# A change to a kernel

A Trainium2 kernel in raw Bass. Each change is traced through the code before it is run; then its result is given, and at the end why.

## The inputs

From the reference program:

~~~python
kernel_name = 'mk_seq_preln_d1_jaxref_r4_95ad8f'
~~~

The reference program's inputs, by name, type and shape:

~~~text
L0_attn_hidden_states: float32 [1, 2048, 512]
L0_attn_Wq: float32 [512, 512]
L0_attn_Wk: float32 [512, 512]
L0_attn_Wv: float32 [512, 512]
L0_attn_Wb: float32 [512, 8]
L0_attn_conv_q: float32 [512, 4]
L0_attn_conv_k: float32 [512, 4]
L0_attn_conv_v: float32 [512, 4]
L0_attn_norm_w: float32 [64]
L0_attn_Wo: float32 [512, 512]
L0_ffn_gate_w: float32 [16, 512]
L0_ffn_expert_up_w: float32 [16, 704, 512]
L0_ffn_expert_down_w: float32 [16, 512, 352]
L0_ffn_shared_up_w: float32 [1408, 512]
L0_ffn_shared_down_w: float32 [512, 704]
~~~

## The kernel

This version passes the check below. Parts that the changes do not touch are left out, as marked.

~~~python
from contextlib import ExitStack
import concourse.bass as bass
from concourse import mybir
F32 = mybir.dt.float32
I32 = mybir.dt.int32
ALU = mybir.AluOpType
ACT = mybir.ActivationFunctionType
AX = mybir.AxisListType
P = 128
T, D = 2048, 512
H, DH = 8, 64
NT = T // P
DC = D // P
# ... lines 14 to 18 left out
I = 352
# ... lines 20 to 31 left out
PAIRS = NT // 2
PW = 2 * P
C = 64
HB = C // 2
SLOTS = 6
# ... lines 37 to 39 left out
FRONT_W = DC * D * 3 + 3 * DC * (HALO + PW) + 2 * D + 2 * DC * PW + ACC_RING * PW + DC * PW + 2 * HB * HB
# ... lines 41 to 55 left out
FUSED = 10
# ... lines 57 to 63 left out
def fill_slot(u, s):
    return SLOTS * (u - FILL_AT[0]) + s - FILL_AT[1]
# ... lines 66 to 154 left out
def least(eng, sem, n):
    if n > 0:
        eng.wait_ge(sem, n)
def attention(nc, es, x_d, wq_d, wk_d, wv_d, wb_d, cq_d, ck_d, cv_d, nw_d, wo_d, gw_d, shu_d, shd_d, region, wsh,
# ... lines 159 to 178 left out
    xnT = [carve(DC, PW) for _ in range(2)]
    xin = [carve(D) for _ in range(2)]
    assert taken[0] >= SHARED_W
    raw = carve(3 * DC, HALO + PW)
    acc = [carve(PW) for _ in range(ACC_RING)]
    vT = carve(DC, PW)
# ... lines 185 to 192 left out
    kq = [sb(f"kq{i}", [P, 2 * DC, PW]) for i in range(KQ_RING)]
# ... lines 194 to 203 left out
    acc = acc + [sb(f"acc_more{i}", [P, PW])[:, :] for i in range(ACC_MORE)]
# ... lines 205 to 210 left out
    Rs, Us, S = sb("Rs", [P, D]), sb("Us", [P, D]), sb("S", [P, HH * DH])
# ... lines 212 to 219 left out
    def bank(name, n=1):
        return es.enter_context(nc.psum_tensor(name, [P, n, D], F32))
    pProj, pS, pT0, pT1, pG, pC = bank("pProj"), bank("pS"), bank("pT0"), bank("pT1"), bank("pG", 2), bank("pC", 2)
# ... lines 223 to 233 left out
    (s_st1, s_r1, s_xn, s_xTp, s_xnT, s_bp, s_th, s_proj, s_raw, s_halo, s_conv, s_silu, s_ktp, s_ktc, s_ksq, s_kss,
     s_qtp, s_qsq, s_qss, s_vtp, s_vh, s_coef, s_qe, s_G, s_N, s_Pp, s_PT, s_I, s_Wp, s_W, s_Xp, s_X, s_TT,
     s_Rp, s_R, s_Up, s_U, s_Op, s_O, s_Sp, s_S, s_osq, s_so, s_on, s_oTp, s_oT, s_yp, s_x2, s_st2, s_r2, s_x2n,
     s_x2Tp, s_x2g, s_lgp, s_lg, s_QS, s_hb, s_ske, s_ng, c_dve, c_pool, c_conv) = (sem(n) for n in (
         "ln1_stats", "ln1_rstd", "xn_ready", "xnT_psum", "xnT_ready", "beta_psum", "tanh_done", "proj_psum", "raw_ready",
         "halo_ready", "conv_done", "silu_done", "k_tok_psum", "k_tok_ready", "k_squared", "k_sums",
# ... lines 240 to 243 left out
         "x2nT_psum", "x2nT_ready", "logit_psum", "logits_ready", "QS_psum", "beta_halves", "k_sums_eps", "ng_ready", "dve_chain", "pool_chain", "conv_chain"))
    def pair_ok(p):
        return 0 <= p < PAIRS
    def opening(u, s):
        return SLOTS * (u + 6) + s
    def place(p, i):
        if p >= 2:
            return 3 * DC * p + i
        return DC * p + i if i < DC else 2 * DC * (p + 1) + i - DC
    def chunk(n):
        if n >= 6 * DC:
            return divmod(n, 3 * DC)
        if n < 2 * DC:
            return divmod(n, DC)
        p, i = divmod(n - 2 * DC, 2 * DC)
        return p, i + DC
# ... lines 260 to 265 stand in the diff
        return 0 <= t < NT
    def capped(t):
        return max(0, min(t, NT))
    def tok(t, c=None):
# ... lines 270 to 276 stand in the diff
        return slice(n * w, n * w + w)
    def by_head(ap):
        return ap.rearrange("p (h d) -> p h d", d=DH)
    def by_half(ap):
        return ap.rearrange("p (n f d) -> p f n d", f=2, d=DH)
    def half_major(ap):
        return ap.rearrange("p (f n d) -> p f n d", f=2, d=DH)
    def two_banks(ps, rows=slice(0, P)):
        return ps[rows, :, 0:HH * DH].rearrange("p f (n d) -> p f n d", d=DH)
    def heads_of(ap, t, w=DH):
        one = ap[:, H * (t % 2):H * (t % 2) + H]
        return one.rearrange("p (n f) -> p f n", f=2).unsqueeze(3).to_broadcast([P, 2, HH, w])
    def quads(ap):
        return ap.rearrange("p (c n) -> p c n", n=P)
    def block_rows(ap, b):
# ... lines 292 to 295 left out
    with nc.Block() as block:
        @block.sync
        def _(sp):
# ... lines 299 to 353 left out
            def zero_rows():
                if zeroed[0] < NQ:
# ... lines 356 to 370 left out
            for u in range(FIRST, LAST):
                even = u % 2 == 0
                for s in range(SLOTS):
                    if s == 0:
                        p = (u + 8) // 2
                        if even and pair_ok(p) and p > 0:
# ... lines 377 to 381 left out
                        if tile_ok(u - 2):
# ... lines 383 to 385 left out
                    if s == 4 and not even and u > -3 and tile_ok(u + 5) and not late_gram(u):
                        store_gram(u + 5)
                    if s == 5 and not even and u > -3 and tile_ok(u + 6) and not late_gram(u):
                        load_lanes(u + 5)
                        store_gram(u + 6)
                    if s == 0 and even and u >= 0 and tile_ok(u + 5) and not late_gram(u - 1):
                        load_lanes(u + 5)
                    if late_gram(u - 1) and s in (0, 4):
                        store_gram(u + 4 + s // 4)
                    if late_gram(u - 1) and s in (2, 5):
# ... lines 396 to 413 left out
                    if s == 2 and tile_ok(u - 2):
# ... lines 415 to 419 left out
                    if s == 3 and tile_ok(u):
# ... lines 421 to 423 left out
                    if s >= 4 and u % 4 == 3 and tile_ok(u + 1) and u + 1 > 0:
# ... lines 425 to 433 left out
                    if u == 10 and s == 3:
                        sp.wait_ge(s_proj, 3 * DC * PAIRS)
                        sp.wait_ge(s_bp, PAIRS)
                        sp.wait_ge(s_xTp, NT)
                        load_shared_up(0)
                    if u == 10 and s == 5:
                        sp.wait_ge(s_silu, 3 * DC * PAIRS)
# ... lines 441 to 463 left out
            assert zeroed[0] == NQ
# ... lines 465 to 467 left out
        def _(pool):
# ... lines 469 to 497 left out
            def halo(p, part):
# ... lines 499 to 501 left out
                pool.tensor_copy(raw[:, sec, 0:HALO], raw[:, sec, PW:PW + HALO]).then_inc(s_halo, 1)
# ... lines 503 to 515 left out
            def scale_inverse(t):
                if t < FUSED:
# ... lines 518 to 541 left out
            for u in range(FIRST, LAST):
                even = u % 2 == 0
                for s in range(SLOTS):
                    if s == 0:
                        if tile_ok(u):
                            scale_inverse(u)
                        if tile_ok(u - 2):
                            rstd2(u - 2)
                        if not even and pair_ok((u + 7) // 2) and u != -5:
                            rstd1((u + 7) // 2)
                    if s == 1 and tile_ok(u - 1):
# ... lines 553 to 563 left out
                    if s == 0 and not even and pair_ok((u + 5) // 2) and u != -3:
                        beta_halves((u + 5) // 2)
                    if s == (4 if late_gram(u) else 2) and not even and pair_ok((u + 5) // 2) and u != -3:
# ... lines 567 to 569 left out
                    if s == (3 if (u + 4) // 2 in LATE else 2) and even and pair_ok((u + 6) // 2) and u + 6 > 2:
                        halo((u + 6) // 2, 2)
                    if s == 4 and even and pair_ok((u + 4) // 2) and u != -4 and u + 4 < NT - 2 and (u + 4) // 2 not in LATE:
# ... lines 573 to 575 left out
                    if s == 3 and u + 3 == NT - 2:
                        q_coefs(PAIRS - 1)
                    if s == 5 and not even and pair_ok((u + 7) // 2) and u + 7 > 2:
# ... lines 579 to 582 left out
        def _(act):
# ... lines 584 to 602 left out
            def scale_blocks(t):
# ... lines 604 to 606 left out
                for f in range(2):
                    for n in range(HH):
                        h = H * (t % 2) + 2 * n + f
                        ins = act.activation(NP[t % NP_RING][:, cols(HH * f + n)], pG[:, f, cols(n)], ACT.Copy,
# ... lines 611 to 616 left out
            def raw_copy(g):
# ... lines 618 to 624 left out
                act.activation(raw[:, at, HALO:], proj_bank(g), ACT.Copy).then_inc(s_raw, 1)
                act.activation(acc[g % len(acc)], proj_bank(g), ACT.Copy, scale=cw[:, at, TAPS - 1:TAPS])\
                   .then_inc(s_raw, 1)
# ... lines 628 to 637 left out
            def k_rows(t):
                act.wait_ge(s_ktp, t + 1)
                least(act, s_Sp, 2 * (t - KT_RING) + 2)
                if t in (2, 3):
                    act.wait_ge(s_kss, t - 1)
                else:
                    least(act, s_qss, t - 1)
                act.activation(ktok[t % KT_RING][:, :], pT0[:, 0, :], ACT.Copy).then_inc(s_ktc, 1)
                act.activation(sq[t % 2][:, :], pT0[:, 0, :], ACT.Square).then_inc(s_ksq, 1)
# ... lines 647 to 652 left out
            def w_copy(t):
                act.wait_ge(s_Wp, t + 1)
                least(act, s_Xp, t)
                for c in range(2):
                    r = slice(C * c, C * c + HB)
                    act.activation(Wt[r, :], pT1[r, 0, 0:H * HB], ACT.Copy).then_inc(s_W, 1)
            def x_copy(t):
                act.wait_ge(s_Xp, t + 1)
                for c in range(2):
                    r = slice(C * c, C * c + HB)
                    act.activation(TT[t % TT_RING][r, :].rearrange("p (g n) -> p g n", n=C)[:, :, HB:C],
                                   pT1[r, 0, 0:H * HB].rearrange("p (g n) -> p g n", n=HB), ACT.Copy).then_inc(s_X, 1)
            def u_copy(t, c):
# ... lines 666 to 668 left out
                act.activation(Us[r, :].rearrange("p (f m) -> p f m", f=2), pC[r, :, 0:HH * DH], ACT.Copy).then_inc(s_U, 1)
# ... lines 670 to 672 left out
            def o_copy(t, c):
# ... lines 674 to 676 left out
                act.activation(by_half(osb[t % 2][r, :]), two_banks(pC, r), ACT.Copy).then_inc(s_O, 1)
# ... lines 678 to 696 left out
            def shared_silu(n):
# ... lines 698 to 702 left out
                act.activation(ssg[n % 2][0:m, :], (pProj if n % UNITS else pT0)[0:m, 0, :], ACT.Silu).then_inc(s_ssg, 1)
            def exps(i):
                lo, n = ROUTES[i][:2]
                act.wait_ge(route["s_z"], i + 1)
                z = route["z"][:, lo:lo + n, :]
                act.activation(z, z, ACT.Exp).then_inc(route["s_e"], 1)
                act.activation(th[:, :], zeros[:, 0:2 * H], ACT.Silu)
            act.wait_ge(s_S0, 1)
            act.wait_ge(s_const, 5)
            act.activation(th[:, :], zeros[:, 0:2 * H], ACT.Silu)
            for u in range(FIRST, LAST):
                even = u % 2 == 0
                pk = (u + 6) // 2
                old = (u + 4) // 2
                new = (u + 7) // 2
                for s in range(SLOTS):
                    if tile_ok(u) and s in (2, 5):
# ... lines 720 to 725 stand in the diff
                        raw_copy(3 * DC * ((u + 5) // 2) + SLOTS + s)
                    if u + 4 == NT - 2 and s < 2:
                        raw_copy(3 * DC * old + SLOTS + 4 + s)
                    if tile_ok(u) and s in (1, 4):
                        u_copy(u, s // 3)
                    if tile_ok(u) and s == 4:
                        o_copy(u, 0)
# ... lines 733 to 741 stand in the diff
                    if opening(u, s) in (2, 3):
                        xnT_copy(opening(u, s))
                    if opening(u, s) == 9:
                        tanh(1)
                    if opening(u, s) in (10, 11):
                        k_rows(opening(u, s) - 8)
                    if opening(u, s) in (14, 15):
                        scale_v(opening(u, s) - 14)
                    if opening(u, s) in (28, 29):
                        scale_v(opening(u, s) - 26)
                    if opening(u, s) in (18, 19):
                        q_squares(opening(u, s) - 18)
                    if even and old in LATE and s in (1, 2, 3):
                        silu(3 * DC * old + 4 + 2 * s)
                        silu(3 * DC * old + 5 + 2 * s)
                    if even and s == (4 if old == PAIRS - 1 else 1) and pair_ok(old) and old not in LATE:
                        silu(3 * DC * old + 10)
                        silu(3 * DC * old + 11)
                    if even and s in (2, 3) and old == 1:
                        q_squares(s)
                    if even and s in ((4, 5) if old in LATE else (3, 5)) and pair_ok(pk):
                        for g in range(2):
                            silu(3 * DC * pk + (0 if s < 5 else 2) + g)
                    if not even and s in (1, 3, 5) and pair_ok((u + 5) // 2) and (u + 5) // 2 not in LATE:
                        for g in range(2):
                            silu(3 * DC * ((u + 5) // 2) + 3 + s + g)
                    if not even and s == 5 and (u + 5) // 2 in LATE:
                        for g in range(2):
                            silu(3 * DC * ((u + 5) // 2) + DC + g)
                    if even and s in ((4, 5) if old in LATE else (2, 3)) and pair_ok(old) and 1 < old < PAIRS - 1:
                        q_squares(2 * old + s % 2)
                    if s == 5 and u + 4 == NT - 2:
# ... lines 774 to 781 stand in the diff
                        if s in (3, 4):
                            xnT_copy(2 * new + s - 3)
                    if s == 0 and tile_ok(u - 1):
                        o_square(u - 1)
                    if s == 1 and tile_ok(u - 2):
                        make_x2n(u - 2)
                    if s == 2 and tile_ok(u - 2):
# ... lines 789 to 796 stand in the diff
        @block.tensor
        def _(pe):
            def turn(bank_, src, done):
                for c in range(DC):
                    mm = pe.transpose(bank_[:, 0, cols(c, P)], src(c), ident[:, :])
                mm.then_inc(done, 1)
            def xT(t):
                p = t // 2
                pe.wait_ge(s_xn, t + 1)
                if t == 2:
                    pe.wait_ge(s_th, 1)
                elif t % 2 == 0:
                    least(pe, s_ksq, 2 * p)
                    if t == 4:
                        pe.wait_ge(s_qsq, 2)
                else:
                    pe.wait_ge(s_xnT, t)
                turn(pT0, lambda c: xin[t % 2][:, cols(c, P)], s_xTp)
            def betas(p):
                pe.wait_ge(s_xnT, 2 * p + 2)
                if p == 0:
                    pe.wait_ge(s_wload, 4 * 16)
                if p == 1:
                    pe.wait_ge(s_ksq, 2)
                for h in range(2):
                    for k in range(DC):
                        for c in range(2):
                            mm = pe.matmul(pT0[cols(c, C), 0, H * h:H * h + H], xnT[p % 2][:, k, tok(h, c)], wb[:, k, :],
                                           start=(k == 0), stop=(k == DC - 1))
                mm.then_inc(s_bp, 1)
            def project(g):
                p, i = chunk(g)
                w = (1, 2, 0)[i // DC]
                if i == 0:
# ... lines 831 to 837 stand in the diff
                mm.then_inc(s_proj, 1)
            def kT(t):
                p = t // 2
                pe.wait_ge(s_silu, place(p, DC - 1) + 1)
                if t % 2 == 0:
                    pe.wait_ge(s_th, p + 1)
                    if p == 0:
                        pe.wait_ge(s_xnT, 4)
                    if p >= 2:
                        pe.wait_ge(s_vh, 2 * p)
                    if p - 1 in LATE:
                        pe.wait_ge(s_qsq, 2 * p)
                else:
                    pe.wait_ge(s_ksq, t)
                turn(pT0, lambda m: kq[p % KQ_RING][:, m, tok(t)], s_ktp)
            def qT(t):
# ... lines 854 to 861 left out
                if t % 2 == 0:
                    pe.wait_ge(s_th, min(p + 2, PAIRS))
# ... lines 864 to 867 left out
            def vT_turn(t):
# ... lines 869 to 871 left out
                elif t == NT - 2:
                    pe.wait_ge(s_silu, place(PAIRS - 1, 2 * DC - 1) + 1)
# ... lines 874 to 883 left out
            def gram(t, u):
                p = t // 2
                least(pe, s_N, t)
                if t % 2 == 0 or late_gram(u - 1):
                    least(pe, s_PT, capped(u + 2))
                for n in range(HH):
                    for c in range(2):
                        for f in range(2):
                            kk = kq[p % KQ_RING][half(f), n, tok(t, c)]
                            mm = pe.matmul(pG[cols(c, C), f, cols(n)], kk, kk, start=True, stop=True)
                mm.then_inc(s_G, 1)
            def scores_wait(t):
                least(pe, s_N, capped(t + 5 if t % 2 and not late_gram(t - 2) else t + 4))
            def score(t, n, f, c):
                p = t // 2
                return pe.matmul(pG[cols(c, C), f, cols(n)], kq[p % KQ_RING][half(f), n, tok(t, c)],
                                 kq[p % KQ_RING][half(f), DC + n, tok(t, c)], start=True, stop=True)
            def scores(t):
                scores_wait(t)
# ... lines 903 to 907 left out
            def merge_w(t):
                pe.wait_ge(s_tl[t % TT_RING], 32 * (t // TT_RING + 1))
                least(pe, s_x2, t - 1)
                for g in range(H):
                    for c in range(2):
                        lo = slice(C * c + HB, C * c + C)
                        mm = pe.matmul(pT1[C * c:C * c + HB, 0, cols(g, HB)], NP[t % NP_RING][lo, g * C:g * C + HB],
                                       TT[t % TT_RING][lo, g * C + HB:g * C + C], start=True, stop=True)
                mm.then_inc(s_Wp, 1)
            def merge_x(t):
                pe.wait_ge(s_tt[t % TT_RING], 64 * (t // TT_RING + 1))
                pe.wait_ge(s_W, 2 * t + 2)
                for g in range(H):
                    for c in range(2):
                        up = slice(C * c, C * c + HB)
                        mm = pe.matmul(pT1[up, 0, cols(g, HB)], NP[t % NP_RING][up, g * C:g * C + HB],
                                       Wt[up, cols(g, HB)], start=True, stop=True)
                mm.then_inc(s_Xp, 1)
            def hop_r(t, c):
                least(pe, s_S, 2 * t + c)
                if t == 0:
                    pe.wait_ge(s_raw, 2 * EARLY)
# ... lines 930 to 933 left out
                for n in range(HH):
                    for f in range(2):
                        r_mm = pe.matmul(pC[cols(c, C), f, cols(n)], kq[t // 2 % KQ_RING][half(f), n, tok(t, c)],
# ... lines 937 to 949 left out
            def score_product(t, c, n, f):
                r, g = cols(c, C), HH * f + n
                return pe.matmul(pC[r, f, cols(n)], PT[t % 2][r, cols(g)], Us[r, cols(g)], start=False, stop=True,
                                 skip_group_check=True)
            def wait_scores(t, c):
                pe.wait_ge(s_PT, t + 1)
                pe.wait_ge(s_U, 2 * t + c + 1)
                pe.wait_ge(s_QS, 2 * t + c + 1)
            def hop_u(t, c):
                if t < FUSED:
# ... lines 960 to 966 left out
                for n in range(HH):
                    for f in range(2):
                        g = HH * f + n
                        u_mm = pe.matmul(pC[r, f, cols(n)], TT[t % TT_RING][r, cols(g)], Rs[r, cols(g)], start=True, stop=True)
# ... lines 971 to 976 left out
            def hop_o(t, c):
                pe.wait_ge(s_ktc, t + 1)
                pe.wait_ge(s_U, 2 * t + c + 1)
                r = cols(c, C)
                for n in range(HH):
                    for f in range(2):
                        mm = pe.matmul(pC[r, f, cols(n)], kq[t // 2 % KQ_RING][half(f), DC + n, tok(t, c)],
                                       S[half(f), cols(n)], start=(n == 0), stop=False, skip_group_check=True)
                mm.then_inc(s_QS, 1)
                for n in range(HH):
                    for f in range(2):
                        mm = pe.matmul(pS[half(f), 0, cols(n)], ktok[t % KT_RING][r, cols(2 * n + f)],
                                       Us[r, cols(HH * f + n)], start=False, stop=False, skip_group_check=True)
                mm.then_inc(s_Sp, 1)
            def hop_u_and_scores(t):
                if t < FUSED:
                    pe.wait_ge(s_TT, t + 1)
                else:
                    pe.wait_ge(s_X, 2 * t + 2)
                pe.wait_ge(s_R, 2 * t + 1)
                scores_wait(t + 1)
                r = cols(0, C)
                for n in range(HH):
                    for f, between in ((0, ((1, 1), (0, 0), (1, 0))), (1, ((0, 1),))):
                        g = HH * f + n
                        u_mm = pe.matmul(pC[r, f, cols(n)], TT[t % TT_RING][r, cols(g)], Rs[r, cols(g)], start=True, stop=True)
                        if (n, f) == (HH - 1, 1):
                            u_mm.then_inc(s_Up, 1)
                        for sf, sc in between:
                            s_mm = score(t + 1, n, sf, sc)
                s_mm.then_inc(s_Pp, 1)
            def oT_turn(t):
                pe.wait_ge(s_on, t + 1)
                least(pe, s_x2g, t)
                turn(pT1, lambda c: osb[t % 2][:, cols(c, P)], s_oTp)
            def out_proj(t):
                pe.wait_ge(s_oT, t + 1)
                if t == 0:
                    pe.wait_ge(s_wos, DC)
# ... lines 1016 to 1042 left out
            def shared_gate(n, k):
                gr, c = divmod(n, UNITS)
                if k == 0:
                    if n == 1:
                        pe.wait_ge(s_raw, 2 * 3 * DC * PAIRS)
# ... lines 1048 to 1051 left out
                mm = pe.matmul(pProj[:, 0, :], wsh["up"][:, k, at:at + P], xg[gr % 2][:, k, :],
# ... lines 1053 to 1064 left out
            def shared_down(j, c):
                i = j % TPG
                mm = pe.matmul((pProj, pT0)[j % 2][:, 0, :], sa[:, c, P * i:P * i + P], wsh["down"][:, c, :],
# ... lines 1068 to 1070 left out
            def shared_down_edge(j):
# ... lines 1072 to 1079 left out
                pe.matmul((pProj, pT0)[j % 2][:, 0, :], sa[rows, 0, P * i:P * i + P], wsh["down"][rows, 0, :],
# ... lines 1081 to 1103 left out
                mm = pe.matmul(pS[:, 0, cols(i % 2, P)], zeros[:, 0:P], zeros[:, 0:P], start=(i == 0), stop=False,
                               skip_group_check=True)
            mm.then_inc(s_zS, 1)
            for u in range(FIRST, LAST):
                even = u % 2 == 0
                pk = (u + 6) // 2
                pq = (u + 5) // 2
                old = (u + 4) // 2
                new = (u + 7) // 2
                for s in range(SLOTS):
                    if tile_ok(u) and s in (0, 3):
                        hop_r(u, s // 3)
                    if (u, s) == (NT, 0):
                        last_scores()
                    if tile_ok(u) and s in (2, 5):
# ... lines 1119 to 1124 stand in the diff
                        project(3 * DC * pq + SLOTS + s)
                    if old == PAIRS - 1 and even and s < 2:
                        project(3 * DC * old + SLOTS + 4 + s)
                    if s == 1 and tile_ok(u) and tile_ok(u + 1):
                        hop_u_and_scores(u)
                    elif tile_ok(u) and s in (1, 4):
                        hop_u(u, s // 3)
                    if opening(u, s) in (2, 3):
                        xT(opening(u, s))
                    if opening(u, s) in (1, 9):
                        betas(opening(u, s) // 9)
                    if opening(u, s) in (10, 11):
                        kT(opening(u, s) - 8)
                    if opening(u, s) in (9, 11, 13, 15):
                        gram((opening(u, s) - 9) // 2, u)
                    if opening(u, s) in (14, 15):
                        vT_turn(opening(u, s) - 14)
# ... lines 1142 to 1160 stand in the diff
                        if even and pair_ok(old) and 0 < old < PAIRS - 1:
                            (vT_turn if old in LATE else qT)(2 * old)
                        if even and old == PAIRS - 1:
                            vT_turn(2 * old)
                        if not even and pair_ok(pq) and pq >= 2 and not late_gram(u):
                            gram(2 * pq, u)
                        if late_gram(u - 1):
                            gram(u + 5, u)
                    if s == 3:
                        if tile_ok(u - 1):
                            oT_turn(u - 1)
                        if even and pair_ok(old) and 0 < old < PAIRS - 1:
                            (vT_turn if old in LATE else qT)(2 * old + 1)
                        if even and old == PAIRS - 1:
                            vT_turn(2 * old + 1)
                        if not even and pair_ok(new) and new != 1:
                            xT(2 * new)
                    if s == 4:
                        if tile_ok(u - 1):
                            out_proj(u - 1)
                        if even and pair_ok(old) and 0 < old < PAIRS - 1:
                            (qT if old in LATE else vT_turn)(2 * old)
                        if not even and pair_ok(new) and new != 1:
                            xT(2 * new + 1)
# ... lines 1185 to 1196 stand in the diff
        @block.vector
        def _(dve):
            links, convs = [0], [0]
            def link(ins):
                ins.then_inc(c_dve, 1)
                links[0] += 1
            def linked():
                dve.wait_ge(c_dve, links[0])
            def ln1_stats(p):
                least(dve, s_r1, p)
                for i in range(2):
                    dve.wait_ge(s_xl[i], 16 * (p + 1))
                    link(dve.bn_stats(st1[:, i, :], xin[i][:, :]))
                linked()
                for i in range(2):
                    dve.bn_aggr(mv1[:, i, :], st1[:, i, :]).then_inc(s_st1, 1)
            def conv(g):
                dve.wait_ge(s_raw, 2 * (g + 2))
                if g == 0:
                    dve.wait_ge(s_wload, 4 * 16)
                for j in range(TAPS - 1):
                    if j:
                        dve.wait_ge(c_conv, convs[0])
                    for h in range(2):
                        i = chunk(g + h)[1]
                        at = DC * (1, 2, 0)[i // DC] + i % DC
                        ins = dve.scalar_tensor_tensor(out=acc[(g + h) % len(acc)], in0=raw[:, at, j:j + PW],
# ... lines 1224 to 1230 left out
            def k_sums(t):
                dve.wait_ge(s_ksq, t + 1)
                least(dve, s_ske, t // 2)
                dve.tensor_reduce(sk[:, cols(t % 2, H)], by_head(sq[t % 2][:, :]), AX.X, ALU.add).then_inc(s_kss, 1)
# ... lines 1235 to 1258 left out
            def scale_gram(t):
# ... lines 1260 to 1264 left out
                dve.tensor_tensor(half_major(NP[t % NP_RING][:, :]), two_banks(pG), heads_of(ng[t // 2 % 4], t), ALU.mult)\
                   .then_inc(s_N, 1)
            def mask_scores(t):
                dve.wait_ge(s_Pp, t + 1)
                least(dve, s_Op, 2 * t - 2)
                dve.tensor_tensor(half_major(PT[t % 2][:, :]), two_banks(pG),
                                  causal[:, :].unsqueeze(1).unsqueeze(1).to_broadcast([P, 2, HH, C]), ALU.mult)\
                   .then_inc(s_PT, 1)
            def residual(t, c):
# ... lines 1274 to 1277 left out
                dve.tensor_tensor(half_major(Rs[r, :]), two_banks(pC, r), by_half(vh[t % VH_RING][r, :]), ALU.subtract)\
# ... lines 1279 to 1409 left out
            def shared_gated(n):
# ... lines 1411 to 1413 left out
                if n == 0:
                    dve.wait_ge(s_vtp, NT)
                    dve.wait_ge(s_silu, 3 * DC * PAIRS)
# ... lines 1417 to 1426 left out
            def shared_sums(j):
                dve.wait_ge(s_shl[j % 2], 16 * (j // 2 + 1))
                dve.wait_ge(s_sdn, j + 1)
                dve.tensor_tensor(sq[j % 2][:, :], sq[j % 2][:, :], (pProj, pT0)[j % 2][:, 0, :], ALU.add).then_inc(s_sacc, 1)
# ... lines 1431 to 1448 left out
            for u in range(FIRST, LAST):
                even = u % 2 == 0
                pk = (u + 6) // 2
                pq = (u + 5) // 2
                old = (u + 4) // 2
                g0 = 3 * DC * (pk if even else pq)
                for s in range(SLOTS):
                    if s in (0, 3) and tile_ok(u):
                        residual(u, s // 3)
                    if s == 2 and tile_ok(u) and tile_ok(u + 1):
                        mask_scores(u + 1)
                    if s == 0 and FUSED <= u < NT:
                        scaled_x(u)
                    if even and pair_ok(old):
# ... lines 1463 to 1465 left out
                        if s == 0 and old < PAIRS - 1 and old not in LATE:
# ... lines 1467 to 1473 left out
                        if s in (3, 4) and 0 < old < PAIRS - 1 and old not in LATE:
                            q_sums(2 * old + s - 3)
                        if s == 1 and old == PAIRS - 1:
                            inverse(NT // 4 - 1, 0)
                        if s == 2 and old == PAIRS - 1:
                            inverse(NT // 4 - 1, 1)
                            make_v(2 * old)
                        if s == 3 and old == PAIRS - 1:
                            make_v(2 * old + 1)
                            conv(3 * DC * old + 10)
                        if s == 5 and old == PAIRS - 1:
                            inverse(NT // 4 - 1, 4)
                        if s == (4 if old == 1 else 5) and 0 < old < PAIRS - 1 and old not in LATE:
# ... lines 1487 to 1489 left out
                    if not even and s == 0 and pair_ok((u + 3) // 2) and 2 < u + 3 < NT - 2 and (u + 3) // 2 not in LATE:
# ... lines 1491 to 1495 left out
                    if (u, s) == (FIRST, SLOTS - 1):
# ... lines 1497 to 1500 left out
                        ln1_stats(1)
                    if opening(u, s) in (11, 12):
                        k_sums(opening(u, s) - 9)
                        if opening(u, s) == 12:
                            coefs(1)
                    if opening(u, s) in (14, 16):
                        scale_gram((opening(u, s) - 10) // 2)
                    if opening(u, s) in (14, 15):
                        make_v(opening(u, s) - 14)
                    if opening(u, s) in (19, 20):
                        q_sums(opening(u, s) - 19)
                    if s == 3 and late_gram(u - 1):
                        scale_gram(u + 5)
                    if s == 1 and tile_ok(u - 1):
                        o_sums(u - 1)
# ... lines 1516 to 1524 stand in the diff
                            k_sums(2 * pq + 1)
                            coefs(pq)
                        if s == 4 and pq == 0:
                            scale_gram(0)
                        if s in (3, 5) and pq > 1 and not late_gram(u):
                            scale_gram(2 * pq + s // 4)
                        if s == 5 and late_gram(u):
                            scale_gram(2 * pq)
                        if s in (0, 2, 4) and pq not in LATE:
                            conv(g0 + 4 + s)
                        if s == 4 and pq in LATE:
                            conv(g0 + 4)
                    if s == 1 and tile_ok(u - 3):
                        logits(u - 3)
                    if s == 1 and u == -1:
                        mask_scores(0)
                    if s == 5 and tile_ok(u - 1) and u - 1 != NT - 7:
                        make_x2(u - 1)
                    if s == 5 and even and pair_ok(pk + 1) and pk + 1 > 1:
                        ln1_stats(pk + 1)
# ... lines 1545 to 1558 left out
                    for lo, n, at_u, at_s in ROUTES:
                        part = SLOTS * (u - at_u) + s - at_s
# ... lines 1561 to 1568 left out
NF = K * T // P
NM = E // 2
NQ = NF + NM
# ... lines 1572 to 1574 left out
RING, AHEAD = 4, 2
# ... lines 1576 to 1583 left out
assert sorted(block_of(q) for q in range(NQ)) == list(range(NQ))
assert all(q <= i + (i + 3) // 8 <= q + 1 for q in range(NQ) if not is_mixed(q) for i in [block_of(q)])
# ... lines 1586 to 1597 left out
    both = part(2 * TPG * E * E)
    pa, pb = both[:, 0:TPG * E * E], both[:, TPG * E * E:]
    cmp_ = part(NT, E)
    before, ones = part(P), part(P)
# ... lines 1602 to 1759 left out
def experts(nc, es, wex_d, xs_d, acc_d, x2n_d, xT_d, lg, pos, lists, region, wsh, route, sh, out):
# ... lines 1761 to 1774 left out
    xs = [xg[0][:, i, :] for i in range(RING)]
# ... lines 1776 to 1778 left out
    y = [xg[1][:, i, :] for i in range(RING)]
    mt = [sb(f"mt{i}", [P, RW - D]) for i in range(RING)]
    wq, ix = [sb(f"wq{i}", [P, 1]) for i in range(RING)], [sb(f"ix{i}", [P, 1], I32) for i in range(RING)]
# ... lines 1782 to 1784 left out
    pG, pU = [bank(f"pG{i}") for i in range(2)], [bank(f"pU{i}") for i in range(2)]
    pD = [bank(f"pD{i}") for i in range(TPG)]
    pYq = pD[2]
    pA, pYlast = [pG[1], pU[1], pD[3]], pD[1]
# ... lines 1789 to 1793 left out
    s_xl, s_ml = [sem(f"slots_loaded{i}") for i in range(RING)], [sem(f"slot_meta{i}") for i in range(RING)]
# ... lines 1795 to 1801 left out
    def run_slots(eng, body):
        for q in range(NQ + 1):
# ... lines 1804 to 1806 left out
    def last(q):
        return q >= NQ - 1
    def end(q):
        return q == NQ
# ... lines 1811 to 1819 left out
    def attention_stored(eng):
# ... lines 1821 to 1825 left out
        eng.wait_ge(s_zeroed, 16 * NQ)
    with nc.Block() as block:
        @block.sync
        def _(sp):
# ... lines 1830 to 1857 left out
            for s in range(NS, E):
                sp.wait_ge(s_w, 16 * LOADS * s)
                done = sp.value_load(lists["until"][0:1, s - NS:s - NS + 1], min_val=1, max_val=NQ)
# ... lines 1861 to 1866 left out
            sp.wait_ge(s_add, 16 * adds_before(NQ))
        @block.gpsimd
        def _(pool):
# ... lines 1870 to 1890 left out
            def body(q, par):
# ... lines 1892 to 1895 left out
                for h in range(2 if is_mixed(q - 1) else 1):
                    to = ixm[h] if is_mixed(q - 1) else ix[(q - 1) % RING]
                    least(pool, s_add, 16 * (adds_before(q - 1) + h))
                    pool.indirect_dma_start(out=flat, out_offset=bass.IndirectOffsetOnAxis(ap=to[:, 0:1], axis=0),
                                            in_=y[(q - 1) % RING][:, :], in_offset=None, bounds_check=T - 1, oob_is_err=False,
# ... lines 1901 to 1903 left out
        def _(act):
            def silu(n):
# ... lines 1906 to 1908 left out
                act.activation(ssg[n % 2][0:m, :], (pG if n % UNITS else pU)[n % 2][0:m, :], ACT.Silu).then_inc(s_ssg, 1)
# ... lines 1910 to 1914 left out
            def load_rows(q):
                least(act, s_xT, q - RING + 1)
                for b in range(BLOCKS):
                    act.dma_start(xs[q % RING][B * b:B * b + B, :].rearrange("p (a c) -> p a c", a=BLOCKS),
                                  xv[block_of(q)][:, :, P * b:P * b + P]).then_inc(s_xl[q % RING], 16)
            def load_meta(q):
                least(act, s_ex, q - RING + 1)
                act.dma_start(mt[q % RING][:, :], mv[block_of(q)][:, D:RW]).then_inc(s_ml[q % RING], 16)
# ... lines 1923 to 1925 left out
                    if begin <= q < begin + DC + len(IC):
                        return m, q - begin
                return None
            def load_mixed(m, part):
                for piece in range(PIECES * part, min(PIECES * part + PIECES, 2 * (DC + len(IC)))):
                    h, c = piece % 2, piece // 2
                    n, at, width = (P, 2 * I * c, 2 * I) if c < DC else (IC[c - DC], UPW + D * (c - DC), D)
                    rows = weights_from(act, "mixed", 2 * m + h)
                    act.dma_start(wm[0:n, h, at:at + width], rows[0:n, at:at + width]).then_inc(s_wm if c < DC else s_wmd, 16)
            def body(q, par):
                if first(q):
                    for i in range(2):
                        act.wait_ge(s_scat[i], 16 * NT * K // 2)
                    load_rows(0)
                    load_meta(0)
# ... lines 1941 to 1950 stand in the diff
                    act.activation(g[:, :], pG[0][:, 0:I], ACT.Silu).then_inc(s_g, 1)
                if q == NQ - 1:
                    act.wait_ge(s_yp, NQ - 2)
                    for c in (0, 2):
                        act.wait_ge(s_lap, c + 1)
                        act.activation(aT[par][0:IC[c], c, :], pA[c][0:IC[c], 0:P], ACT.Copy).then_inc(s_laT, 1)
                if not first(q):
                    act.wait_ge(s_yp, q)
                    act.wait_ge(s_ex, q)
# ... lines 1960 to 1965 stand in the diff
                    load_mixed(*part_of(q))
            route_act(act)
            for n in range(EARLY_UNITS, NG * UNITS):
                silu(n)
                if n in BY_POOL:
                    up_copy(n)
            run_slots(act, body)
        @block.vector
        def _(dve):
            def gated(n):
                c = n % UNITS
                dve.wait_ge(s_ssg, n + 1)
                if c:
                    dve.wait_ge(s_sup, ups_until(n))
                    dve.tensor_tensor(sa[:, c, :], ssg[n % 2][:, :], pU[n % 2][:, :], ALU.mult).then_inc(s_sa, 1)
# ... lines 1981 to 1991 left out
            def turn_rows(q, par):
                dve.wait_ge(s_xl[q % RING], 64 * (q // RING + 1))
                least(dve, s_up, q - 1)
                dve.transpose(xsT[par][:, :, :].rearrange("p k (a i) -> p a k i", a=BLOCKS),
                              xs[q % RING][:, :].rearrange("p (a k j) -> p a k j", a=BLOCKS, k=DC)).then_inc(s_xT, 1)
# ... lines 1997 to 2006 left out
            def take_meta(q):
                r = q % RING
# ... lines 2009 to 2014 left out
                dve.wait_ge(s_ml[r], 16 * (q // RING + 1))
                least(dve, s_y, q - RING + 1)
                least(dve, s_add, 16 * adds_before(q - RING + 1))
# ... lines 2018 to 2027 left out
            def body(q, par):
                if not last(q):
                    turn_rows(q + 1, 1 - par)
                if not end(q):
# ... lines 2032 to 2035 left out
                    if q == NQ - 1:
                        dve.wait_ge(s_yp, NQ - 2)
# ... lines 2038 to 2057 left out
        def _(pe):
            def up(n):
# ... lines 2060 to 2069 left out
                for p, at, done in ((pG[n % 2], P * (2 * c - 1), s_sgp), (pU[n % 2], P * 2 * c, s_sup)):
# ... lines 2071 to 2096 left out
            def project(out, rows, q, weights, at):
                if is_mixed(q):
                    for k in range(DC):
                        for h in range(2):
                            half = slice(HR * h, HR * h + HR)
                            mm = pe.matmul(out[half, 0:I], rows[:, k, half], wm[:, h, 2 * I * k + at:2 * I * k + at + I],
                                           start=(k == 0), stop=(k == DC - 1))
                    return mm
                for k in range(DC):
                    mm = pe.matmul(out[:, 0:I], rows[:, k, :], w[:, bass.ds(weights[0], 1), 2 * I * k + at:2 * I * k + at + I],
                                   start=(k == 0), stop=(k == DC - 1))
                return mm
# ... lines 2109 to 2119 left out
            def turn_last():
                pe.wait_ge(s_eye, 2)
                pe.wait_ge(s_a, NQ)
                for c in range(3):
                    pe.transpose(pA[c][0:IC[c], 0:P], a[:, P * c:P * c + IC[c]], eye[:, :]).then_inc(s_lap, 1)
            def body(q, par):
                if not end(q):
# ... lines 2127 to 2133 left out
                    project(pG[0], xsT[par], q, weights, 0).then_inc(s_gp, 1)
                if not first(q):
                    before = None if is_mixed(q - 1) else weights_of(q - 1)
                if not end(q):
                    least(pe, s_a, q)
                    project(pU[0], xsT[par], q, weights, I).then_inc(s_up, 1)
                if not first(q):
# ... lines 2141 to 2149 left out
                    for c in range(3):
                        if q == NQ - 1 and c == 2:
# ... lines 2152 to 2165 left out
def program(nc, x, wq, wk, wv, wb, cq, ck, cv, nw, wo, gw, wex, shu, shd, out):
    with ExitStack() as es:
# ... lines 2168 to 2171 left out
        xs_d = nc.dram_tensor("slot_rows", (NQ * P, RW), F32, kind="Internal").ap()
# ... lines 2173 to 2235 left out
~~~

## The check

Each version is built for the chip and then run in the instruction-level simulator with its race detector on. The run must end, and the outputs must be finite and agree with the reference within bounds. A version can fail by a data race, a semaphore race, a deadlock, NaN or inf, wrong values, a read of memory that it has not written, or a refusal by the build. The simulator fills memory that was never written with NaN and refuses most reads of bytes that still belong to an earlier tile.

## Change 1, to the kernel above

~~~diff
--- before.py
+++ after.py
@@ -260,6 +260,8 @@
     EARLY = 9 * DC
     INVERT = 21
     ROUTES = ((0, NT - 2 * TPG, NT - TPG, 2), (NT - 2 * TPG, TPG, NT - TPG + 2, 2))
+    def late_turn(u):
+        return 2 if u > 0 else 1
     def late_gram(u):
         return u % 4 == 3 and 0 < u < NT - 8
     def tile_ok(t):
@@ -270,7 +272,9 @@
         lo = P * (t % 2) + (0 if c is None else C * c)
         return slice(lo, lo + (P if c is None else C))
     def proj_bank(g):
-        return pC[:, 0, 0:PW] if g < EARLY and g % 2 else pProj[:, 0, 0:PW]
+        if g < EARLY:
+            return pC[:, 0, 0:PW] if g % 2 else pProj[:, 0, 0:PW]
+        return pProj[:, 0, PW * (g % 2):PW * (g % 2) + PW]
     def half(f):
         return slice(DH * f, DH * f + DH)
     def cols(n, w=DH):
@@ -720,6 +724,8 @@
                         s_copy(u, s // 3)
                     if tile_ok(u - 1) and s == 0:
                         o_copy(u - 1, 1)
+                    if tile_ok(u) and s == 0 and u < FUSED:
+                        x_copy(u)
                     if even and pair_ok(pk):
                         raw_copy(3 * DC * pk + s)
                     if not even and pair_ok((u + 5) // 2) and not (u + 5 == NT - 2 and s >= 4):
@@ -733,9 +739,9 @@
                     for n in range(EARLY_UNITS):
                         if fill_slot(u, s) == event_slot(gate_end(n)):
                             shared_silu(n)
-                    if tile_ok(u) and s == 0 and u < FUSED:
-                        x_copy(u)
-                    if even and s == (0 if pk else 1) and pair_ok(pk) and pk != 1:
+                    if s == 5 and tile_ok(u + 1):
+                        w_copy(u + 1)
+                    if even and s == 1 and pair_ok(pk) and pk != 1:
                         tanh(pk)
                     if opening(u, s) in (1, 2):
                         make_xn(opening(u, s) + 1)
@@ -774,8 +780,8 @@
                         q_squares(NT - 2)
                     if s == 0 and u + 3 == NT - 2:
                         q_squares(NT - 1)
-                    if not even and pair_ok((u + 5) // 2) and s in (0, 1) and u != -3:
-                        k_rows(u + 5 + s)
+                    if not even and pair_ok((u + 5) // 2) and s in (0, late_turn(u)) and u != -3:
+                        k_rows(u + 5 + (s > 0))
                     if not even and pair_ok(new) and new != 1:
                         if s in (1, 2):
                             make_xn(2 * new + s - 1)
@@ -789,8 +795,6 @@
                         x2T_copy(u - 2)
                     if s == 3 and tile_ok(u - 1):
                         oT_copy(u - 1)
-                    if s == 5 and tile_ok(u + 1):
-                        w_copy(u + 1)
                     for i, (lo, n, at_u, at_s) in enumerate(ROUTES):
                         if (u, s) == (at_u, at_s):
                             exps(i)
@@ -831,7 +835,7 @@
                     pe.wait_ge(s_xnT, 2 * p + 2)
                 if p == 0 and i % DC == 0:
                     pe.wait_ge(s_w3[w], 16)
-                least(pe, s_raw, 2 * g if g >= EARLY else 2 * g - 2)
+                least(pe, s_raw, 2 * g - 2)
                 for k in range(DC):
                     mm = pe.matmul(proj_bank(g), w3[:, w, k, cols(i % DC, P)], xnT[p % 2][:, k, :],
                                    start=(k == 0), stop=(k == DC - 1))
@@ -1119,6 +1123,8 @@
                         hop_o(u, s // 3)
                     if s == 1 and u == -1:
                         scores(0)
+                    if s == 0 and tile_ok(u):
+                        merge_x(u)
                     if even and pair_ok(pk):
                         project(3 * DC * pk + s)
                     if not even and pair_ok(pq) and not (pq == PAIRS - 1 and s >= 4):
@@ -1142,19 +1148,17 @@
                     if opening(u, s) in (18, 19):
                         qT(opening(u, s) - 18)
                     if s == 0:
-                        if tile_ok(u):
-                            merge_x(u)
                         if u + 3 == NT - 2:
                             qT(NT - 1)
-                        if even and pair_ok(pk) and pk > 1:
-                            betas(pk)
                         if not even and pair_ok(pq) and pq != 1:
                             kT(2 * pq)
                     if s == 1:
-                        if not even and pair_ok(pq) and pq != 1:
-                            kT(2 * pq + 1)
                         if tile_ok(u - 3):
                             gate(u - 3)
+                        if even and pair_ok(pk) and pk > 1:
+                            betas(pk)
+                    if s == late_turn(u) and not even and pair_ok(pq) and pq != 1:
+                        kT(2 * pq + 1)
                     if s == 2:
                         if tile_ok(u - 2):
                             x2T(u - 2)
@@ -1185,12 +1189,12 @@
                         if not even and pair_ok(pq) and pq >= 2:
                             gram(2 * pq + (not late_gram(u)), u)
                     if s == 5:
-                        if tile_ok(u + 1):
-                            merge_w(u + 1)
                         if even and pair_ok(old) and 0 < old < PAIRS - 1:
                             (qT if old in LATE else vT_turn)(2 * old + 1)
                         if even and old == PAIRS - 1:
                             qT(2 * old)
+                        if tile_ok(u + 1):
+                            merge_w(u + 1)
                     for piece in range(FILL * fill_slot(u, s), FILL * fill_slot(u, s) + FILL):
                         if 0 <= piece < EARLY_MM:
                             shared_piece(piece)
@@ -1516,9 +1520,9 @@
                     if even and pair_ok(pk) and s in ((3, 4) if old in LATE else (2, 4)):
                         conv(g0 + (2 if s == 4 else 0))
                     if not even and pair_ok(pq):
-                        if s in (1, 2) and pq != 1 and not late_gram(u):
-                            k_sums(2 * pq + s - 1)
-                            if s == 2:
+                        if s in (1, late_turn(u) + 1) and pq != 1 and not late_gram(u):
+                            k_sums(2 * pq + (s > 1))
+                            if s > 1:
                                 coefs(pq)
                         if s == 4 and late_gram(u):
                             k_sums(2 * pq)
@@ -1941,10 +1945,6 @@
                     load_rows(1)
                     load_meta(1)
                     load_rows(2)
-                if q + RING - 1 < NQ:
-                    load_rows(q + RING - 1)
-                if q + AHEAD < NQ:
-                    load_meta(q + AHEAD)
                 if not end(q):
                     act.wait_ge(s_gp, q + 1)
                     least(act, s_a, q)
@@ -1960,6 +1960,10 @@
                     least(act, s_add, 16 * adds_before(q - RING))
                     act.activation(y[(q - 1) % RING][:, :], (pYlast if end(q) else pYq)[:, :], ACT.Copy,
                                    scale=wq[(q - 1) % RING][:, 0:1]).then_inc(s_y, 1)
+                if q + RING - 1 < NQ:
+                    load_rows(q + RING - 1)
+                if q + AHEAD < NQ:
+                    load_meta(q + AHEAD)
                 if first(q):
                     act.wait_ge(s_routed, 1)
                 if part_of(q):
~~~

### Trace

1. The diff in order.
- `late_turn(u)`: 2 for u > 0, else 1.
- `proj_bank(g)`: for g >= EARLY = 36, halves of the pProj bank by parity, columns 0-255 or 256-511.
- ACT: `x_copy(u)` goes ahead of `raw_copy`; `w_copy(u + 1)` goes up in slot 5; `tanh(pk)` goes to slot 1; the second `k_rows` goes to slot `late_turn(u)`.
- PE `project`: the wait on s_raw becomes `2 * g - 2` for every g.
- PE: `merge_x` goes ahead of `project`; `betas(pk)` goes to slot 1 (pT0); `kT(2 * pq + 1)` goes to slot `late_turn(u)` (pT0); `merge_w` goes to the end of slot 5 (pT1).
- DVE: the second `k_sums` and `coefs` go one slot later when u > 0 and `late_gram(u)` does not hold.
- Experts, ACT: `load_rows` and `load_meta` go behind the activations (xs, mt, s_xl, s_ml).

2. Shapes of the new banks. `bank("pProj")` is [128, 1, 512] fp32, 2048 bytes per partition, one PSUM bank. With PW = 256, both halves fit: 256 * 1 + 256 = 512. Each matmul stays in one bank. No space changes. Both halves cover all 128 partitions, hence the same four quadrants.

3. Are the bytes of each half protected? `raw_copy(g)` makes two increments of s_raw, both after reading `proj_bank(g)`. `project(g)` waits for 2g - 2, meaning that chunks 0..g-2 have been copied. For g = 38 that is 74, so chunk 36, the previous owner of half 0, is finished. At the switch, g = 36 goes to half 0 of pProj and waits for 70. Chunk 34 was the last even one in pProj 0:256, and chunk 35 was in pC. g = 37 goes to half 1 after 72, with chunk 35 copied. So no bytes are overwritten before they are read.

4. Does `start=(k == 0)` of chunk 37 harm chunk 36? The Trainium skill's PSUM page says that `first_mm` clears the written bits of the bank over the quadrants, not the data. Chunk 36's four matmuls precede chunk 37's on the in-order PE, so its sum is already complete. Values survive this.

5. Is the bank itself protected? Before the change, `2 * g if g >= EARLY` made project(37) wait for s_raw >= 74, with both activations of chunk 36 finished. Now the wait is 72. For the early chunks, `2 * g - 2` went with two separate banks, pC and pProj. Now both owners are in pProj.

6. Does any other wait order project(37) after raw_copy(36)? At u = 0, pk = 3, so slot 0 issues `project(36)` and slot 1 issues `project(37)`. PE order in slot 0 is hop_r(0, 0), merge_x(0), project(36). After that, the printed slot 0 entries are qT for u + 3 == 14 and kT for odd u; neither applies. Slot 1 starts with hops only for s in (0, 3) or (2, 5), and `merge_x` only at s == 0, so project(37) is next apart from shared pieces. i = 1, so the waits under `i == 0` are absent. `fill_slot` pieces stand at the end of a slot; FILL_AT's value is left out, and they are filler matmuls for the shared expert.

7. Some other slots are covered. In slot 2, `hop_o(u, 0)` waits for `s_U >= 2u + 1`, and ACT issues u_copy(u, 0) in slot 1 behind that slot's raw_copy. Slot 5 is alike. In slot 0, the moved `merge_x(u)` waits for `s_W >= 2u + 2`; w_copy(u) is in ACT slot 5 behind raw_copy. Slot 3 has `hop_r(u, 1)` on s_S, but s_copy comes ahead of raw_copy in ACT slot 2. Slot 4 has nothing in front of its project except slot 3 work: oT_turn on s_on, plus turns. Slot 1 has nothing at all for even u.

8. Following u = 0 in time: project(36) finishes and raises s_proj to 37; ACT wakes and reads pProj columns 0-255 twice, once as a Copy into raw and once as a scaled Copy into acc. PE meanwhile needs only s_raw >= 72, which the copies of chunks up to 35 meet, and writes columns 256-511 of the same bank. The Trainium skill's PSUM page says a TensorE write and a ScalarE read of one bank and quadrant at once collide, even at disjoint columns, and that guarding has to go by bank and quadrant. Nothing printed orders these two. The same pattern recurs at u = 2, 4, 6, 8 between slots 0 and 1.

9. Does moving `betas` break pT0? betas(pk) waits for `s_xnT >= 2 * pk + 2`. The last pT0 users before it are xT(2 * new) and xT(2 * new + 1) at odd u - 1, where new = pk, and their copies are what s_xnT counts. tanh(pk) follows in ACT slot 1. kT(2pq) waits for `s_th >= p + 1`, so the beta columns are read before reuse. Closed.

10. Does the later `kT` break pT0 or stall? For u = 1, kT(7) is in slot 2 and waits for s_ksq >= 7, from k_rows(6) in ACT slot 0. k_rows(7) is in ACT slot 2. xT(8) in slot 3 waits for `s_ksq >= 8`, so pT0 is free. On DVE, k_sums(7) and coefs(3) are in slot 3, printed ahead of scale_gram(6) in that slot. Pool's coefficient lines are left out; the printed order shows no cycle.

11. Can merge_x ahead of project deadlock? merge_x(1) needs s_W = 4, from w_copy(1) in ACT slot 5 of u = 0, which needs merge_w(1) at the end of PE slot 5. The turn now in front of it, `qT(5)`, needs squares from slot 4 or earlier as far as is printed. No circle appears.

12. Experts: at q = 0, rows 0, 1, 2 and meta 0, 1 are loaded first, then rows 3 and meta 2 follow. load_rows(q + 3) waits for s_xT >= q, which turn_rows meets without that load. turn_rows(q + 1) uses a row issued trips earlier. The order is later but complete.

13. Weighing: bytes, counts and the moved turns hold up. The remaining fault is the halved pProj bank, where project(37) and the copy of chunk 36 have no order by bank. It is met at the first trip with g >= 36 and should be reported as a PSUM bank conflict, provided the detector judges by bank. Forecast: a data race.

Verdict before the run: it fails with a data race (chance of passing: 17 in 100).

### Result

The version failed with a data race.

~~~text
PsumBankConflict: PSUM bank conflict (core 0): Activation READ(pProj) and the earlier PE WRITE(pProj) both use PSUM bank 0, partitions 0-31, and nothing orders them: the earlier instruction is PE instruction #458 and engine Activation is only synchronized with PE instructions through #454.
Prior Instruction I-3339 :  PE Matmult out=[dt.float32@pProj_set+256:[[512, 128], [1, 256]]] in=[dt.float32@front_region_set+7936:[[16932, 128], [1, 256]], dt.float32@front_region_set+3712:[[16932, 128], [1, 128]]] start_tensor_calc=False stop_tensor_calc=True tile_size=(128, 128) tile_position=(0, 0)  update:S[proj_psum]++1
Current Instruction I-1560 : ACT Activation wait:S[silu_done]>=29 out=[dt.float32@front_region_set+10255:[[16932, 128], [1, 256]]] in=[dt.float32@pProj_set:[[512, 128], [1, 256]], 0, 1, 0] func=ActivationFunctionType.Copy  update:S[raw_ready]++1
~~~

## Trying a fix

Steps 5, 6 and 8 found it. PE #458 is `project(37)`'s last matmul, writing `pProj_set+256`; I-1560 is `raw_copy(36)`'s first read of `pProj_set`, synchronized only through #454, chunk 36's end. All eight banks are taken; one cure is to let `project` wait for both copies of chunk g-1.

~~~diff
--- before.py
+++ after.py
@@ -836,5 +836,5 @@
                 if p == 0 and i % DC == 0:
                     pe.wait_ge(s_w3[w], 16)
-                least(pe, s_raw, 2 * g - 2)
+                least(pe, s_raw, 2 * g if g >= EARLY else 2 * g - 2)
                 for k in range(DC):
                     mm = pe.matmul(proj_bank(g), w3[:, w, k, cols(i % DC, P)], xnT[p % 2][:, k, :],
~~~

From g = 36 the wait `2 * g` puts every projection behind both copies of the preceding chunk, so neither half is written while ACT reads the bank. Those copies stand one slot earlier, and `merge_x` and `x_copy` still precede them in order, so no circle appears. The halves and moved turns stay. The risk is a hidden fault in left-out waits, chiefly `vT_turn` after the later `tanh(pk)` on pT0. Chance of passing: 75 in 100.

The patched version passed the check.

The run, which was not on a chip, confirms that the restored wait cures the conflict without a deadlock. It gives up the overlap of a projection from chunk 36 on with the preceding chunk's copies. "one slot earlier" fails for chunk 94, whose predecessor's copies stand three slots earlier. No other printed place needs mending.

## Why change 1 failed

A PSUM bank shared by a TensorE write and a ScalarE read has to be guarded by bank and quadrant, not by address, as the message and the Trainium skill's PSUM page say. Before the change, `2 * g` from EARLY on did that. A chip would be exposed wherever the two accesses overlap in time: the page reports error 1004 and wrong reads, disjoint columns included.

The trace in hindsight. The trace's forecast was right. Steps 5, 6 and 8 decided it. The message settles the doubt in step 6 about the unseen `FILL_AT`: the conflicting write comes only four PE instructions after the last one that Activation is synchronized with, which leaves no room for filler matmuls between the two chunks. It also settles step 13's proviso that the detector judges by bank. Steps 10 and 11 rested partly on left-out Pool and turn waits. The patched version keeps the moved turns and passes, so no deadlock arises from them there. Step 9 is incomplete: the next turn after `betas(pk)` on even u is in slot 2, before the `kT(2pq)` it names, and for `qT` the printed guard is `pe.wait_ge(s_th, min(p + 2, PAIRS))`.

To carry over. When a double buffer is made from two halves of one PSUM bank and its wait is loosened by one chunk, check that the next matmul still waits for the other half's reader, since within one bank and quadrant disjoint columns do not separate TensorE from ScalarE or VectorE.
